# A change to a kernel

A Trainium2 kernel in raw Bass. Each change is traced through the code before it is run; then its result is given, and at the end why.

## The inputs

The reference program's inputs, by name, type and shape:

~~~text
x: float32 [3125, 256]
src: int32 [50000]
dst: int32 [50000]
edge_attr_64: float32 [50000, 64]
L0_gnn_W1: float32 [256, 256]
L0_gnn_b1: float32 [256]
L0_gnn_W2: float32 [256, 256]
L0_gnn_b2: float32 [256]
L0_gnn_W3: float32 [256, 256]
L0_gnn_b3: float32 [256]
L1_gnn_Wv: float32 [256, 256]
L1_gnn_bv: float32 [256]
L1_gnn_wq: float32 [256]
L1_gnn_bq: float32 []
L1_gnn_wk: float32 [256]
L1_gnn_bk: float32 []
L2_gnn_eps: float32 []
L2_gnn_ee_w1: float32 [64, 256]
L2_gnn_ee_b1: float32 [256]
L2_gnn_ee_w2: float32 [256, 256]
L2_gnn_ee_b2: float32 [256]
L2_gnn_w1: float32 [256, 1024]
L2_gnn_b1: float32 [1024]
L2_gnn_g1: float32 [1024]
L2_gnn_be1: float32 [1024]
L2_gnn_w2: float32 [1024, 1024]
L2_gnn_b2: float32 [1024]
L2_gnn_g2: float32 [1024]
L2_gnn_be2: float32 [1024]
L2_gnn_w3: float32 [1024, 256]
L2_gnn_b3: float32 [256]
L2_gnn_bn_g: float32 [256]
L2_gnn_bn_b: float32 [256]
L3_gnn_W1: float32 [256, 256]
L3_gnn_a1_src: float32 [256]
L3_gnn_a1_dst: float32 [256]
L3_gnn_b1: float32 [256]
L3_gnn_W2: float32 [256, 256]
L3_gnn_a2_src: float32 [256]
L3_gnn_a2_dst: float32 [256]
L3_gnn_b2: float32 [256]
~~~

## The kernel

This version passes the check below. Parts that the changes do not touch are left out, as marked.

~~~python
import numpy as np
from contextlib import ExitStack
import concourse.bass as bass
from concourse import mybir
F32 = mybir.dt.float32
F16 = mybir.dt.float16
BF16 = mybir.dt.bfloat16
I32 = mybir.dt.int32
U16 = mybir.dt.uint16
ALU = mybir.AluOpType
ACT = mybir.ActivationFunctionType
AX = mybir.AxisListType
N, D, E, EDIM, HID = 3125, 256, 50000, 64, 1024
P = 125
NB = N // P
NPAIR = E // (2 * P)
PAD = 128
LO = 2048.0
BIG = 1e30
LN_EPS = 1e-5
SLOPE = 0.2
# ... lines 22 to 30 stand in the diff
def sb_of(nc, ctx):
    return lambda name, shape, dt: ctx.enter_context(nc.sbuf_tensor(name, shape, dt))
def sem_of(nc, ctx):
    def sem(name):
        TAKEN.append(nc.alloc_semaphore(name))
        return TAKEN[-1]
    return sem
def recycle(nc):
    nc.clear_and_free_semaphores(TAKEN)
    TAKEN.clear()
    nc.all_engine_barrier()
def row_bcast(vec, parts, n):
    return bass.AP(vec.tensor, vec.offset, [[0, parts], [1, n]])
# ... lines 44 to 82 stand in the diff
                sp.dma_start(k.windows_dram, lohi_i[:]).then_inc(s_out, 16)
                sp.dma_start(k.place_dram, place_i[:].rearrange("b h a -> b (h a)")).then_inc(s_out, 16)
                sp.dma_start(k.base_dram, base[:].rearrange("b h a -> b (h a)")).then_inc(s_out, 16)
# ... lines 86 to 213 stand in the diff
                             else k.windows[0:1, bass.ds(b * 3 + n, 1)])
        def window_regs(eng, name):
            regs = [eng.alloc_register(f"{name}_window_{n}") for n in ("lo", "hi", "passes")]
            next_window(eng, regs, 0)
            return regs
        def window(eng, regs, b):
            lo = eng.snap(regs[0], min_val=0, max_val=NPAIR - 1)
            hi = eng.snap(regs[1], min_val=1, max_val=NPAIR)
# ... lines 222 to 239 stand in the diff
                for half in range(2):
                    sp.dma_start(w_in[half * EDIM:(half + 1) * EDIM, 0, :], ee_w1).then_inc(s_w, 16)
                sp.wait_ge(s_set, 1)
                for row in (B_HI, B_LO):
                    sp.dma_start(w_in[row:row + 1, 1, :], ee_b1[None, :]).then_inc(s_w, 16)
                regs = window_regs(sp, "sp")
                done = sp.alloc_register("sp_pairs")
                sp.reg_mov(done, 0)
                def bring(first):
                    t = sp.snap(done)
                    sp.wait_ge(s_flo, t + 1)
                    sp.wait_ge(s_fhi, t * 2 + 2)
                    sp.wait_ge(s_ea, t * 16 + 16)
                    sp.dma_start(ea[:, bass.ds(t % 2, 1)].rearrange("p a e -> p (a e)"),
                                 eaT[:, bass.ds(first, 2 * P)]).then_inc(s_ea, 16)
                    sp.reg_add(done, done, 1)
                with sp.Fori(0, NB) as b:
                    lo, hi, passes = window(sp, regs, b)
# ... lines 258 to 264 stand in the diff
                sp.sem_inc(s_seen, 1)
# ... lines 266 to 272 stand in the diff
                def body(b, more):
                    pool.wait_ge(s_out_a, b * 2 + 4)
                    pool.wait_ge(s_out_v, b * 2 + 4)
                    pool.sem_inc(s_seen, 1)
                    pool.dma_start(dram(k.a_dram, b), a_out[:]).then_inc(s_store, 16)
# ... lines 278 to 284 stand in the diff
                    if more:
                        pool.wait_ge(s_table, b * 32 + 64)
                        pool.sem_inc(s_tabled, 1)
                    pool.wait_ge(s_masks, b + 1)
                    pool.sem_inc(s_seen, 1)
                    pool.dma_start(dram(k.m_dram, b), m_out[:]).then_inc(s_mstore, 16)
                    pool.wait_ge(s_mstore, b * 16 + 16)
                    pool.sem_inc(s_mfree, 1)
                with pool.Fori(0, NB - 2) as b:
                    body(b, True)
                for b in range(NB - 2, NB):
                    body(b, False)
                pool.wait_ge(s_x, 16)
            @block.vector
            def _(dve):
# ... lines 300 to 309 stand in the diff
                dve.drain()
                dve.tensor_tensor(w_in[0:EDIM, 0, :], w_in[0:EDIM, 0, :], w_hi[0:EDIM], ALU.subtract)
                dve.tensor_copy(w_low[EDIM:128], w_in[EDIM:128, 1, :])
                dve.drain()
                dve.tensor_scalar(w_low[0:EDIM], w_in[0:EDIM, 0, :], LO, None, ALU.mult)
                dve.tensor_tensor(w_in[B_LO:B_LO + 1, 1, :], w_in[B_LO:B_LO + 1, 1, :], w_low[B_LO:B_LO + 1], ALU.subtract)
# ... lines 316 to 319 left out
                done = dve.alloc_register("dve_pairs")
                dve.reg_mov(done, 0)
                def low_features(t, n):
                    dve.wait_ge(s_fhi, t * 2 + (6 + 2 * n))
                    dve.scalar_tensor_tensor(pair_of(f_hilo[EDIM:128], t + n), slot_of(ea[EDIM:128], t + n), SCALE,
                                             pair_of(f_hilo[EDIM:128], t + n), ALU.mult, ALU.subtract).then_inc(s_flo, 1)
                def masks(b):
                    dve.wait_ge(s_out_a, b * 2 + 4)
                    dve.wait_ge(s_out_v, b * 2 + 4)
                    dve.wait_ge(s_mfree, b + 1)
                    dve.tensor_scalar(m_out[:], a_out[:], 0.0, -BIG, ALU.is_equal, ALU.mult)
# ... lines 331 to 375 stand in the diff
                with dve.Fori(FIRST_HIGH, NB) as b:
                    body(b, "high")
                masks(NB - 1)
            @block.scalar
            def _(act):
                act.preload_act_table(ACT.Relu)
                act.wait_ge(s_set, 2)
                regs = window_regs(act, "act")
# ... lines 384 to 391 stand in the diff
                    act.activation(pair_of(f_low[0:EDIM], t + n), slot_of(ea[0:EDIM], t + n), ACT.Copy,
                                   scale=SCALE / LO).then_inc(s_fhi, 1)
                def body(b, first=False):
                    lo, hi, passes = window(act, regs, b)
# ... lines 396 to 405 stand in the diff
                    act.wait_ge(s_free, b + 1)
# ... lines 407 to 440 stand in the diff
                        mm = pe.matmul(mlp[:, i], one_of(f_low, t + n, i), w_low[0:B_LO + 1], start=False, stop=True,
                                       skip_group_check=True)
# ... lines 443 to 449 stand in the diff
                        if bank == 0 or bank == 2:
                            pe.wait_ge(s_out_a, b * 2 + (1 + bank // 2))
                        if bank == 4 or bank == 6:
# ... lines 453 to 483 stand in the diff
                    body(b)
def in_steps(eng, step, tail):
    for i in range(GB):
        step(i, i)
    with eng.Fori(1, NG) as it:
# ... lines 489 to 492 left out
def at(s, lag, first=0):
    return not isinstance(s, int) or first <= s - lag < NB
# ... lines 495 to 505 left out
        sb, sem = sb_of(nc, ctx), sem_of(nc, ctx)
# ... lines 507 to 547 left out
        self.passes = 0
# ... lines 549 to 551 left out
def stage_aggregate(nc, k, name, ring, last_pass, parts, finish, w, bias, out_parts=None, rb1=None, eps=None):
    gin = finish == "gin"
    with ExitStack() as ctx:
        sb0, sem0 = sb_of(nc, ctx), sem_of(nc, ctx)
        sb = lambda n, s, d: sb0(f"{name}_{n}", s, d)
        sem = lambda n: sem0(f"{name}_{n}")
        a_ring = ring.tile
        before = ring.passes * NG * 16
# ... lines 560 to 580 left out
        with nc.Block() as block:
            @block.sync
            def _(sp):
                sp.dma_start(wt[:], w.rearrange("(h p) n -> p h n", h=2)).then_inc(s_w, 16)
                sp.dma_start(brow[:], row_bcast(bias, P, D)).then_inc(s_w, 16)
                if gin:
                    sp.dma_start(rb1row[:], row_bcast(rb1, P, D)).then_inc(s_w, 16)
                    sp.dma_start(eps1[:], row_bcast(eps, P, 1)).then_inc(s_w, 16)
# ... lines 589 to 591 left out
                with sp.Fori(1, NG) as it:
                    for i in range(GB):
# ... lines 594 to 596 left out
                        if gin:
                            sp.wait_ge(s_er, it * GB + (i - GB + 1))
                            sp.dma_start(e_in[:, i, :], k.e_dram[bass.ds(b, 1)].rearrange("a p n -> (a p) n")).then_inc(s_e[i], 16)
# ... lines 600 to 604 left out
            def _(pe):
                pe.wait_ge(s_w, 16 * nw)
                def step(s, i, it=None):
                    if at(s, 0):
                        pe.wait_ge(ring.loaded[i], before + 16 if it is None else it * 16 + (before + 16))
                        bank = BANK3[i]
# ... lines 611 to 624 left out
                    if at(s, 2):
# ... lines 626 to 629 left out
                        for h in range(2):
                            mm = pe.matmul(ps_y, zt[:, j, h, :], wt[:, h, :], start=(h == 0), stop=(h == 1))
# ... lines 632 to 718 left out
def stage_project(nc, k, name, mx, source, norm, w, bias, wq, wk, bq=None, bk=None):
    with ExitStack() as ctx:
        sb0, sem0 = sb_of(nc, ctx), sem_of(nc, ctx)
        sb = lambda n, s, d: sb0(f"{name}_{n}", s, d)
        sem = lambda n: sem0(f"{name}_{n}")
# ... lines 724 to 728 left out
        base = sb("base", [P, 2], F32)
        shift = sb("shift", [P, NB], F32)
# ... lines 731 to 738 left out
        with nc.Block() as block:
# ... lines 740 to 773 left out
            def _(pe):
                pe.wait_ge(s_wt, 1)
                def step(s, i):
# ... lines 777 to 782 left out
                    if at(s, 1):
# ... lines 784 to 787 left out
                        for h in range(2):
                            mm = pe.matmul(ps_y[BANK3[j]], xt[:, j, h, :], wt[:, h, :], start=(h == 0), stop=(h == 1))
# ... lines 790 to 866 left out
        sem = lambda n: sem_of(nc, ctx)(f"{name}_{n}")
# ... lines 868 to 899 left out
def stage_attention(nc, k, name, mx, finish, bias=None):
# ... lines 901 to 903 left out
    with ExitStack() as ctx:
        sb0, sem0 = sb_of(nc, ctx), sem_of(nc, ctx)
        sb = lambda n, s, d: sb0(f"{name}_{n}", s, d)
        sem = lambda n: sem0(f"{name}_{n}")
# ... lines 908 to 914 left out
        diag = sb("diag", [P, 2, GB, P], F32)
        ones = sb("ones", [P, P], F32)
# ... lines 917 to 923 left out
        s_w, s_qmax, s_tr, s_diag, s_bc, s_r, s_e, s_x, s_p, s_pv, s_out, s_set = (sem(v) for v in (
            "w", "qmax", "tr", "diag", "bc", "r", "e", "x", "p", "pv", "out", "set"))
# ... lines 926 to 943 left out
        with nc.Block() as block:
# ... lines 945 to 1089 left out
            def _(pe):
# ... lines 1091 to 1106 left out
                def body(g, first, last):
                    for c in range(NB):
                        pe.wait_ge(s_p, g * NB + (c + 1))
                        for j in range(GB):
                            if c == 0 and not first:
                                pe.wait_ge(s_out, (g - 1) * GB + (j + 1))
                            mm = pe.matmul(k.ps[0:P, j, 0:D + 1], p[:, p_slot(c), j, :], k.h[:, c, :],
# ... lines 1114 to 1122 left out
def stage_mlp(nc, k, w):
    KH = HID // 128
    US, WS = 16.0, 64.0
    W2_SLOTS = 4
    with ExitStack() as ctx:
        sb, sem = sb_of(nc, ctx), sem_of(nc, ctx)
# ... lines 1129 to 1133 left out
        rows = sb("m_rows", [P, 2, HID], F32)
# ... lines 1135 to 1148 left out
        s_w, s_in, s_tr0, s_ht = sem("m_w"), sem("m_in"), sem("m_tr0"), sem("m_ht")
# ... lines 1150 to 1169 left out
        with nc.Block() as block:
            @block.gpsimd
            def _(pool):
                pool.memset(others[:], 1.0)
                pool.drain()
                pool.affine_select(out=others[:], in_=others[:], compare_op=ALU.not_equal, fill=0.0, base=0,
                                   pattern=[[-1, P]], channel_multiplier=1)
# ... lines 1177 to 1215 left out
            def _(pe):
# ... lines 1217 to 1222 left out
                def first(b, begin=False):
# ... lines 1224 to 1226 left out
                    for n in range(2):
                        for c in range(2):
                            mm = pe.matmul(ps_m[0][:, n, :], ht[:, c, :], w1[:, c, n * 512:(n + 1) * 512],
# ... lines 1230 to 1244 left out
                def second_low(b, n):
                    for c in range(KH):
                        if n == 0 and c % 4 == 0:
                            pe.wait_ge(s_ulo, b * 2 + (c // 4 + 1))
                        mm = pe.matmul(ps_m[1][:, n, :], ut_lo[:, c, :], w2_hi[:, c, n * 512:(n + 1) * 512],
                                       start=False, stop=(c == KH - 1), skip_group_check=True)
                    mm.then_inc(s_mm[1], 1)
                def third(b):
                    for c in range(KH):
                        pe.wait_ge(s_ut[1], b * KH + (c + 1))
                        mm = pe.matmul(ps_3, ut[:, 1, c, :], w3[:, c, :], start=(c == 0), stop=(c == KH - 1))
# ... lines 1256 to 1261 left out
                def part(b, begin, end):
# ... lines 1263 to 1287 left out
            def _(act):
# ... lines 1289 to 1314 left out
                def part(b, begin, end):
# ... lines 1316 to 1340 left out
            def _(dve):
# ... lines 1342 to 1348 left out
                def add_bias(l, b, halves, begin=False):
                    many = len(halves)
# ... lines 1351 to 1356 left out
                    part = slice(halves[0] * 512, (halves[-1] + 1) * 512)
# ... lines 1358 to 1370 left out
                def bring(b, begin=False):
                    if not begin:
                        dve.wait_ge(s_tr0, b)
                    dve.tensor_scalar(hin[:], blk(k.y, b), 1.0, None, ALU.mult).then_inc(s_in, 1)
# ... lines 1375 to 1393 left out
                def low(b):
                    for m in range(2):
                        half = slice(m * 4, (m + 1) * 4)
                        dve.wait_ge(s_ut[0], b * KH + 4 * (m + 1))
                        dve.tensor_tensor(ut_lo[:, half], ut[:, 0, half], ut_hi[:, half],
                                          ALU.subtract).then_inc(s_ulo, 1)
                def before():
# ... lines 1401 to 1406 left out
                    for c in range(KH):
                        dve.wait_ge(s_whi, c + 1)
                        dve.scalar_tensor_tensor(w2_lo[:, c], w2_in[:, c % W2_SLOTS], WS, w2_hi[:, c], ALU.mult,
                                                 ALU.subtract).then_inc(s_wlo, 1)
                def part(b, begin, end):
# ... lines 1412 to 1423 left out
                blocks(dve, before, part)
                add_bias(1, NB - 1, (1,), begin=True)
                factors(1, NB - 1)
                out(NB - 1)
def stage_last(nc, k, out):
    with ExitStack() as ctx:
        sem = sem_of(nc, ctx)
        s_var, s_root, s_norm, s_store = sem("o_var"), sem("o_root"), sem("o_norm"), sem("o_store")
        rows = out.rearrange("(b p) d -> p b d", p=P)
        with nc.Block() as block:
# ... lines 1434 to 1445 left out
            def _(sp):
                for n in range(NG):
                    sp.wait_ge(s_norm, n + 1)
                    sp.dma_start(rows[:, n * GB:(n + 1) * GB], groups_of(k.xs)[n]).then_inc(s_store, 16)
                sp.wait_ge(s_store, 16 * NG)
def program(nc, ins, outs):
    TAKEN.clear()
    with ExitStack() as ctx:
        sb = sb_of(nc, ctx)
        k = Core()
        k.ps = ctx.enter_context(nc.psum_tensor("ps", [128, 8, 512], F32))
        k.ident = sb("ident", [128, 128], F32)
        k.ident16 = sb("ident16", [P, P], F16)
        k.windows = sb("windows", [1, 3 * (NB + 1)], I32)
        k.deg, k.deg1, k.dinv, k.dinv_lo, k.rstd, k.mean, k.q, k.kk, k.q_slope = (sb(v, [P, NB], F32) for v in (
            "deg", "deg1", "dinv", "dinv_lo", "rstd", "mean", "q", "kk", "q_slope"))
        k.xs = sb("xs", [P, NB, D], F32)
# ... lines 1463 to 1482 stand in the diff
            sbg = sb_of(nc, gcn)
            pa, pb = sbg("parts_a", [P, NB, 2 * D], F16), sbg("parts_b", [P, NB, 2 * D], F16)
            ring = Ring(nc, gcn, "a_ring")
            stage_first_split(nc, k, ring, pa)
            stage_aggregate(nc, k, "g1", ring, False, pa, "gcn", ins["W1T"], ins["L0_gnn_b1"], out_parts=pb)
# ... lines 1488 to 1497 left out
        with ExitStack() as gin:
            pa = sb_of(nc, gin)("parts_c", [P, NB, 2 * D], F16)
# ... lines 1500 to 1518 left out
_AS_THEY_ARE = ("x", "dst", "L0_gnn_b1", "L0_gnn_b2", "L0_gnn_b3", "L1_gnn_Wv", "L1_gnn_bv", "L1_gnn_wq", "L1_gnn_bq",
# ... lines 1520 to 1539 left out
~~~

## The check

Each version is built for the chip and then run in the instruction-level simulator with its race detector on. The run must end, and the outputs must be finite and agree with the reference within bounds. A version can fail by a data race, a semaphore race, a deadlock, NaN or inf, wrong values, a read of memory that it has not written, or a refusal by the build. The simulator fills memory that was never written with NaN and refuses most reads of bytes that still belong to an earlier tile. The race detector takes semaphore waits and drains, with what follows from them, as order. Queue order serves between TensorE's matmuls and transposes, except in the row-tile case below; on another engine it does not order a compute instruction's write after an earlier compute instruction's read, whatever the distance. It also counts as data races, when nothing orders them, two engines on one PSUM bank and 32-partition quadrant, reads included; two matmuls from different row tiles of one tiling mode into one bank and quadrant; and two Pool instructions in which different Q7 cores both read or both write the same 16 partitions, the cores being counted from each operand's start partition. A wait on an engine's compute instruction covers its earlier compute instructions. Most reads of SBUF or PSUM bytes last written under another tensor's name are refused, padding included.

## Change 1, to the kernel above

~~~diff
--- before.py
+++ after.py
@@ -22,9 +22,9 @@
 GB = 5
 NG = NB // GB
 CENTER = 1562
-W, ROW, PASSES = 42, 126, 3
+UNIT, W, LAST, PASSES = 10, 30, 10, 5
 KEY, FIRST_HIGH = 2600, 13
-MID, MAGIC, LOT = 62, 1.5 * 2 ** 23, 10
+MID, MAGIC = 62, 1.5 * 2 ** 23
 TAKEN = []
 class Core:
     pass
@@ -44,39 +44,37 @@
 def stage_windows(nc, k, dst, srcT, dstT):
     with ExitStack() as ctx:
         sb, sem = sb_of(nc, ctx), sem_of(nc, ctx)
-        H = NPAIR // 2
-        pairs_i = sb("pairs_i", [H, 2, 2 * P], I32)
-        pairs = sb("pairs", [H, 2, 2 * P], F32)
-        ext = sb("ext", [H, 4], F32)
-        diag = sb("diag", [H, 4, H], F32)
+        H, A = NPAIR // 2, 4
+        tiles_i = sb("tiles_i", [H, A, P], I32)
+        tiles = sb("tiles", [H, A, P], F32)
+        ext = sb("ext", [H, 2, A], F32)
+        diag = sb("diag", [H, 2, A, H], F32)
         ones = sb("ones_w", [H, NB], F32)
         blk_lo = sb("blk_lo", [NB, 1], F32)
         blk_hi = sb("blk_hi", [NB, 1], F32)
         blk_end = sb("blk_end", [NB, 1], F32)
-        pair_id = sb("pair_id", [NB, 2, H], F32)
-        meets = sb("meets", [NB, 2, H], F32)
-        begin = sb("begin", [NB, 2, H], F32)
-        end = sb("end", [NB, 2, H], F32)
-        cand = sb("cand", [NB, 2, 2, H], F32)
+        pair_id = sb("pair_id", [NB, A, H], F32)
+        meets = sb("meets", [NB, A, H], F32)
+        begin = sb("begin", [NB, A, H], F32)
+        end = sb("end", [NB, A, H], F32)
+        cand = sb("cand", [NB, 2, A, H], F32)
         wide = sb("wide", [NB, 1], F32)
         fits = sb("fits", [NB, 1], F32)
         lohi = sb("lohi", [NB, 3], F32)
         lohi_i = sb("lohi_i", [NB, 3], I32)
-        place_i = sb("place_i", [NB, H, 2], I32)
-        base = sb("base_w", [NB, H, 2], F32)
+        place_i = sb("place_i", [NB, H, A], I32)
+        base = sb("base_w", [NB, H, A], F32)
         ids_i = sb("ids_i", [P, 2, 2 * NPAIR], I32)
         src_f = sb("src_f", [P, 2 * NPAIR], F32)
         high = sb("src_high", [P, 2 * NPAIR], F32)
-        low = sb("src_low", [P, 2 * NPAIR], F16)
         cut = sb("dst_cut", [P, 2, 2 * NPAIR], F32)
-        lo_iota = sb("lo_iota", [P, PAD], F16)
         s_in, s_tab, s_diag, s_row, s_win, s_out, s_ids = (sem(x) for x in (
             "w_in", "w_tables", "w_diag", "w_rows", "w_windows", "w_out", "w_ids"))
-        rows = k.ps[0:NB, 0, 0:4 * H].rearrange("p (s h) -> p s h", s=4)
+        rows = k.ps[0:NB, 0:2, 0:A * H].rearrange("p s (a h) -> p s a h", a=A)
         with nc.Block() as block:
             @block.sync
             def _(sp):
-                sp.dma_start(pairs_i[:], dst.rearrange("(p a e) -> p a e", a=2, e=2 * P)).then_inc(s_in, 16)
+                sp.dma_start(tiles_i[:], dst.rearrange("(h a e) -> h a e", a=A, e=P)).then_inc(s_in, 16)
                 sp.dma_start(ids_i[:, 0], srcT).then_inc(s_ids, 16)
                 sp.dma_start(ids_i[:, 1], dstT).then_inc(s_ids, 16)
                 sp.wait_ge(s_win, 1)
@@ -86,128 +84,139 @@
                 sp.wait_ge(s_out, 48)
                 sp.dma_start(k.windows[:, 0:3 * NB], k.windows_dram.rearrange("b s -> (b s)")[None, :]).then_inc(s_out, 16)
                 sp.dma_start(k.place[:, 0, :], k.place_dram[0:1]).then_inc(s_out, 16)
-                sp.dma_start(k.base[:, 0, :], row_bcast(k.base_dram[0], P, NPAIR)).then_inc(s_out, 16)
+                sp.dma_start(k.base[:, 0, :], row_bcast(k.base_dram[0], P, 2 * NPAIR)).then_inc(s_out, 16)
                 sp.wait_ge(s_out, 48 + 3 * 16)
             @block.gpsimd
             def _(pool):
-                pool.iota(k.t_iota[:], pattern=[[KEY, NB], [1, W]], base=0, channel_multiplier=0,
-                          allow_small_or_imprecise_dtypes=True)
-                pool.iota(lo_iota[:], pattern=[[1, PAD]], base=-MID, channel_multiplier=0,
-                          allow_small_or_imprecise_dtypes=True)
-                pool.iota(k.dst_iota[:], pattern=[[1, P]], base=0, channel_multiplier=0,
-                          allow_small_or_imprecise_dtypes=True)
+                pool.memset(k.ident[:], 0.0)
+                pool.drain()
+                pool.affine_select(out=k.ident[:], in_=k.ident[:], compare_op=ALU.not_equal, fill=1.0, base=0,
+                                   pattern=[[-1, 128]], channel_multiplier=1)
                 pool.iota(blk_lo[:], pattern=[[0, 1]], base=0, channel_multiplier=P,
                           allow_small_or_imprecise_dtypes=True)
                 pool.iota(blk_hi[:], pattern=[[0, 1]], base=P, channel_multiplier=P,
                           allow_small_or_imprecise_dtypes=True)
                 pool.iota(blk_end[:], pattern=[[0, 1]], base=P - 1, channel_multiplier=P,
                           allow_small_or_imprecise_dtypes=True)
-                pool.iota(pair_id[:], pattern=[[1, 2], [2, H]], base=1, channel_multiplier=0,
+                pool.iota(pair_id[:], pattern=[[1, 2], [0, 2], [2, H]], base=1, channel_multiplier=0,
                           allow_small_or_imprecise_dtypes=True)
-                pool.memset(k.ident[:], 0.0)
-                pool.drain()
-                pool.affine_select(out=k.ident[:], in_=k.ident[:], compare_op=ALU.not_equal, fill=1.0, base=0,
-                                   pattern=[[-1, 128]], channel_multiplier=1)
                 pool.drain().then_inc(s_tab, 1)
+                pool.iota(k.low_iota[:], pattern=[[1, PAD]], base=-MID, channel_multiplier=0,
+                          allow_small_or_imprecise_dtypes=True)
+                pool.iota(k.dst_iota[:], pattern=[[1, P]], base=0, channel_multiplier=0,
+                          allow_small_or_imprecise_dtypes=True)
+                pool.iota(k.t_iota[:, 0:PASSES - 1], pattern=[[W, PASSES - 1], [1, W], [KEY, NB]], base=0, channel_multiplier=0,
+                          allow_small_or_imprecise_dtypes=True)
+                pool.iota(k.t_iota[:, PASSES - 1, 0:W - UNIT], pattern=[[0, W - UNIT], [0, NB]], base=65535, channel_multiplier=0,
+                          allow_small_or_imprecise_dtypes=True)
+                pool.iota(k.t_iota[:, PASSES - 1, W - UNIT:W], pattern=[[1, UNIT], [KEY, NB]], base=W * (PASSES - 1),
+                          channel_multiplier=0, allow_small_or_imprecise_dtypes=True)
+                pool.iota(k.shift[:, 0:PASSES - 1], pattern=[[W // UNIT, PASSES - 1]], base=0, channel_multiplier=0)
+                pool.iota(k.shift[:, PASSES - 1:PASSES], pattern=[[0, 1]], base=LAST, channel_multiplier=0)
             @block.vector
             def _(dve):
-                def low_ones(tiles):
-                    for n in tiles:
-                        part = slice(n * LOT, (n + 1) * LOT)
-                        dve.tensor_tensor(k.lo_hot[:, part, :], lo_iota[:].unsqueeze(1).to_broadcast([P, LOT, PAD]),
-                                          low[:, part].unsqueeze(2).to_broadcast([P, LOT, PAD]), ALU.is_equal)
+                def whole(out, x, many):
+                    dve.tensor_scalar(out, x, (many - 1) / -2.0, 1.0 / many, ALU.add, ALU.mult)
+                    dve.drain()
+                    dve.tensor_scalar(out, out, MAGIC, None, ALU.add)
+                    dve.drain()
+                    dve.tensor_scalar(out, out, MAGIC, None, ALU.subtract)
                 dve.memset(ones[:], 1.0)
                 dve.memset(k.windows[:, 3 * NB:], 0)
                 dve.wait_ge(s_in, 16)
-                dve.tensor_copy(pairs[:], pairs_i[:])
-                dve.drain()
-                dve.tensor_reduce(ext[:, 0:2], pairs[:], AX.X, ALU.min)
-                dve.tensor_reduce(ext[:, 2:4], pairs[:], AX.X, ALU.max)
+                dve.tensor_copy(tiles[:], tiles_i[:])
+                dve.drain()
+                dve.tensor_reduce(ext[:, 0], tiles[:], AX.X, ALU.min)
+                dve.tensor_reduce(ext[:, 1], tiles[:], AX.X, ALU.max)
                 dve.wait_ge(s_tab, 1)
                 dve.tensor_copy(k.ident16[:], k.ident[0:P, 0:P])
                 dve.drain()
-                for s in range(4):
-                    dve.tensor_scalar(diag[:, s, :], k.ident[0:H, 0:H], ext[:, s:s + 1], None, ALU.mult)
+                for s in range(2):
+                    for a in range(A):
+                        dve.tensor_scalar(diag[:, s, a, :], k.ident[0:H, 0:H], ext[:, s, a:a + 1], None, ALU.mult)
                 dve.drain().then_inc(s_diag, 1)
                 dve.wait_ge(s_ids, 32)
-                dve.tensor_scalar(src_f[:], ids_i[:, 0], float(-MID), None, ALU.add)
+                dve.tensor_scalar(src_f[:], ids_i[:, 0], 1.0, None, ALU.mult)
                 dve.tensor_scalar(k.dst_f[:], ids_i[:, 1], float(-CENTER), None, ALU.add)
                 dve.tensor_scalar(cut[:, 0], ids_i[:, 1], 2000.0, None, ALU.min)
                 dve.tensor_scalar(cut[:, 1], ids_i[:, 1], 1000.0, None, ALU.max)
                 dve.drain()
-                dve.tensor_scalar(high[:], src_f[:], 1.0 / P, MAGIC, ALU.mult, ALU.add)
-                dve.drain()
-                dve.tensor_scalar(high[:], high[:], MAGIC, None, ALU.subtract)
-                dve.drain()
-                dve.scalar_tensor_tensor(low[:], high[:], float(-P), src_f[:], ALU.mult, ALU.add)
+                whole(high[:], src_f[:], P)
+                dve.tensor_scalar(src_f[:], src_f[:], float(-MID), None, ALU.add)
+                dve.drain()
+                dve.scalar_tensor_tensor(k.low[:], high[:], float(-P), src_f[:], ALU.mult, ALU.add)
                 for n in range(2):
                     dve.scalar_tensor_tensor(k.key[:, n], high[:], float(KEY), cut[:, n], ALU.mult, ALU.add)
-                dve.drain()
                 dve.wait_ge(s_row, 1)
-                dve.tensor_scalar(meets[:], rows[:, 2:4, :], blk_lo[:, 0:1], None, ALU.is_ge)
-                dve.tensor_scalar(begin[:], rows[:, 0:2, :], blk_lo[:, 0:1], blk_lo[:, 0:1], ALU.max, ALU.subtract)
-                dve.tensor_scalar(end[:], rows[:, 2:4, :], blk_end[:, 0:1], blk_lo[:, 0:1], ALU.min, ALU.subtract)
-                dve.drain()
-                dve.scalar_tensor_tensor(meets[:], rows[:, 0:2, :], blk_hi[:, 0:1], meets[:], ALU.is_lt, ALU.mult)
-                dve.scalar_tensor_tensor(end[:], end[:], 0.5 - W, begin[:], ALU.add, ALU.is_gt)
-                dve.drain()
+                dve.tensor_scalar(meets[:], rows[:, 1], blk_lo[:, 0:1], None, ALU.is_ge)
+                dve.tensor_scalar(begin[:], rows[:, 0], blk_lo[:, 0:1], blk_lo[:, 0:1], ALU.max, ALU.subtract)
+                dve.tensor_scalar(end[:], rows[:, 1], blk_end[:, 0:1], blk_lo[:, 0:1], ALU.min, ALU.subtract)
+                dve.drain()
+                dve.scalar_tensor_tensor(meets[:], rows[:, 0], blk_hi[:, 0:1], meets[:], ALU.is_lt, ALU.mult)
+                whole(begin[:], begin[:], UNIT)
+                whole(end[:], end[:], UNIT)
+                dve.drain()
+                dve.tensor_scalar(begin[:], begin[:], float(LAST), None, ALU.min)
                 dve.scalar_tensor_tensor(cand[:, 0], pair_id[:], float(NPAIR + 1), meets[:], ALU.subtract, ALU.mult)
                 dve.tensor_tensor(cand[:, 1], pair_id[:], meets[:], ALU.mult)
-                dve.tensor_tensor(end[:], end[:], meets[:], ALU.mult)
-                dve.drain()
+                dve.drain()
+                dve.scalar_tensor_tensor(end[:], end[:], 0.5 - W // UNIT, begin[:], ALU.add, ALU.is_gt)
                 dve.tensor_reduce(lohi[:, 0:1], cand[:, 0], AX.XY, ALU.min)
                 dve.tensor_reduce(lohi[:, 1:2], cand[:, 1], AX.XY, ALU.max)
+                dve.drain()
+                dve.tensor_tensor(end[:], end[:], meets[:], ALU.mult)
+                dve.drain()
                 dve.tensor_reduce(wide[:], end[:], AX.XY, ALU.max)
-                dve.drain()
                 dve.tensor_scalar(lohi[:, 0:1], lohi[:, 0:1], float(NPAIR), float(NPAIR - 1), ALU.add, ALU.min)
+                dve.drain()
                 dve.tensor_scalar(fits[:], wide[:], -1.0, 1.0, ALU.mult, ALU.add)
                 dve.tensor_scalar(lohi[:, 2:3], wide[:], float(PASSES - 1), 1.0, ALU.mult, ALU.add)
-                dve.drain()
                 dve.scalar_tensor_tensor(lohi[:, 1:2], lohi[:, 0:1], 1.0, lohi[:, 1:2], ALU.add, ALU.max)
-                dve.tensor_scalar(begin[:], begin[:], float(ROW - W), fits[:, 0:1], ALU.min, ALU.mult)
+                dve.drain()
+                dve.tensor_scalar(begin[:], begin[:], fits[:, 0:1], None, ALU.mult)
                 dve.drain()
                 dve.tensor_copy(lohi_i[:], lohi[:])
                 dve.tensor_copy(place_i[:].rearrange("b h a -> b a h"), begin[:])
-                dve.tensor_scalar(base[:].rearrange("b h a -> b a h"), begin[:], blk_lo[:, 0:1], None, ALU.add)
+                dve.tensor_scalar(base[:].rearrange("b h a -> b a h"), begin[:], float(UNIT), blk_lo[:, 0:1], ALU.mult, ALU.add)
                 dve.drain().then_inc(s_win, 1)
-                low_ones(range(2 * NPAIR // LOT))
             @block.tensor
             def _(pe):
                 pe.wait_ge(s_diag, 1)
-                for s in range(4):
-                    mm = pe.matmul(rows[:, s, :], ones[:, :], diag[:, s, :], start=(s == 0), stop=True,
-                                   skip_group_check=True)
+                for s in range(2):
+                    for a in range(A):
+                        mm = pe.matmul(rows[:, s, a, :], ones[:, :], diag[:, s, a, :], start=(a == 0), stop=True,
+                                       skip_group_check=True)
                 mm.then_inc(s_row, 1)
 def stage_edges(nc, k, eaT, ee_w1, ee_b1, x):
     SCALE = 16.0
     B_HI, B_LO = EDIM, 96
     with ExitStack() as ctx:
         sb, sem = sb_of(nc, ctx), sem_of(nc, ctx)
-        dst_row = sb("dst_row", [P, P], F16)
-        dst_blk = sb("dst_blk", [P, P], F16)
-        marks = sb("marks", [P, 2, 2, NB, W], F16)
-        dst_hot = sb("dst_hot", [P, 2, 2, P], F16)
+        dst_row = sb("dst_row", [P, PASSES, P], F16)
+        marks = sb("marks", [P, 2, 2, W * NB], F16)
+        low_hot = sb("low_hot", [P, 2, 2, PAD], F16)
+        dst_hot = sb("dst_hot", [P, 2, P], F32)
         ea = sb("ea", [128, 2, 2 * P], F32)
         f_hilo = sb("f_hilo", [128, 2, 2, P], F16)
         f_low = sb("f_low", [B_LO + 1, 2, 2, P], F16)
         w_in = sb("w_in_e", [128, 2, D], F32)
         w_hi = sb("w_hi_e", [128, D], F16)
         w_low = sb("w_low_e", [128, D], F16)
-        r_hi = sb("r_hi", [P, 2, 2, D + 1], F16)
-        r_lo = sb("r_lo", [P, 2, 2, D], F16)
+        r = sb("r_e", [P, 2, 2, D + 1], F32)
         zero = sb("zero_e", [P, 512], F16)
         a_out = sb("a_out", [128, N], F16)
         m_out = sb("m_out", [128, N], BF16)
         e_out = sb("e_out", [P, D], F32)
         s_w, s_set, s_store, s_mstore = (sem(x) for x in ("e_w", "e_set", "e_store", "e_mstore"))
-        s_ea, s_fhi, s_flo, s_mlp, s_rhi, s_rlo, s_marks, s_used, s_acc, s_out_a, s_out_v, s_free, s_masks, s_mfree = (
-            sem(x) for x in ("e_ea", "e_fhi", "e_flo", "e_mlp", "e_rhi", "e_rlo", "e_marks", "e_used", "e_acc", "e_out_a",
+        s_ea, s_fhi, s_flo, s_mlp, s_r, s_hot, s_marks, s_used, s_acc, s_out_a, s_out_v, s_free, s_masks, s_mfree = (
+            sem(x) for x in ("e_ea", "e_fhi", "e_flo", "e_mlp", "e_r", "e_hot", "e_marks", "e_used", "e_acc", "e_out_a",
                              "e_out_v", "e_free", "e_masks", "e_mfree"))
         s_table, s_tabled = sem("e_table"), sem("e_tabled")
         s_seen, s_ready = sem("e_seen"), sem("e_ready")
         s_x = sem("e_x")
+        units = k.ps[:].rearrange("p b (u n) -> p (b u) n", u=2)
         mlp = k.ps[0:P, 7, :].rearrange("p (i f) -> p i f", i=2)
-        esum = k.ps[0:P, 6, 128:128 + D + 1]
+        esum = k.ps[0:P, 6, 254:254 + D + 1]
         def next_window(eng, regs, b):
             for n, reg in enumerate(regs):
                 eng.reg_load(reg, k.windows[0:1, 3 * b + n:3 * b + n + 1] if isinstance(b, int)
@@ -222,18 +231,20 @@
             passes = eng.snap(regs[2], min_val=1, max_val=PASSES)
             next_window(eng, regs, b + 1)
             return lo, hi, passes
+        def one_of(tile, t, i):
+            return tile[:, bass.ds(t % 2, 1), i, :].rearrange("p a e -> p (a e)")
         def slot_of(tile, t):
             return tile[:, bass.ds(t % 2, 1)].rearrange("p a (i e) -> p (a i) e", i=2)
         def pair_of(tile, t):
             return tile[:, bass.ds(t % 2, 1)].rearrange("p a i e -> p (a i) e")
-        def one_of(tile, t, i):
-            return tile[:, bass.ds(t % 2, 1), i, :].rearrange("p a e -> p (a e)")
-        def marks_of(t, i):
-            return marks[:, bass.ds(t % 2, 1), i].rearrange("p a c n -> p (a c) n")
         def dram(t, b):
             return t[b] if isinstance(b, int) else t[bass.ds(b, 1)].rearrange("a p n -> (a p) n")
         def table_row(tile, b):
             return tile[:, b % 2, :] if isinstance(b, int) else tile[:, bass.ds(b % 2, 1), :].rearrange("p a n -> p (a n)")
+        def by_chunk(first, many):
+            return (a_out[:].rearrange("p (c n) -> p c n", c=NB)[:, :, first * UNIT:(first + many) * UNIT].rearrange(
+                        "p c (u d) -> p c u d", u=many),
+                    units[:, first:first + many, 0:UNIT * NB].rearrange("p u (d c) -> p c u d", c=NB))
         with nc.Block() as block:
             @block.sync
             def _(sp):
@@ -258,7 +269,7 @@
                     with sp.Fori(0, passes):
                         with sp.Fori(lo, hi) as j:
                             bring(j * (2 * P))
-                with sp.Fori(0, 2) as n:
+                with sp.Fori(0, 1) as n:
                     bring(n * (2 * P))
                 t = sp.snap(done)
                 sp.wait_ge(s_ea, t * 16 + 16)
@@ -266,7 +277,7 @@
             @block.gpsimd
             def _(pool):
                 pool.dma_start(k.place[:, 1, :], k.place_dram[1:2]).then_inc(s_table, 16)
-                pool.dma_start(k.base[:, 1, :], row_bcast(k.base_dram[1], P, NPAIR)).then_inc(s_table, 16)
+                pool.dma_start(k.base[:, 1, :], row_bcast(k.base_dram[1], P, 2 * NPAIR)).then_inc(s_table, 16)
                 pool.dma_start(k.xs[:], x.rearrange("(b p) d -> p b d", p=P)).then_inc(s_x, 16)
                 pool.wait_ge(s_table, 32)
                 pool.sem_inc(s_tabled, 1)
@@ -278,7 +289,7 @@
                     pool.dma_start(dram(k.e_dram, b), e_out[:]).then_inc(s_store, 16)
                     if more:
                         pool.dma_start(table_row(k.place, b), k.place_dram[bass.ds(b + 2, 1)]).then_inc(s_table, 16)
-                        pool.dma_start(table_row(k.base, b), k.base_dram[bass.ds(b + 2, 1)].to_broadcast([P, NPAIR])
+                        pool.dma_start(table_row(k.base, b), k.base_dram[bass.ds(b + 2, 1)].to_broadcast([P, 2 * NPAIR])
                                        ).then_inc(s_table, 16)
                     pool.wait_ge(s_store, b * 32 + 32)
                     pool.sem_inc(s_free, 1)
@@ -300,10 +311,11 @@
                 dve.memset(w_in[EDIM:128, 1, :], 0.0)
                 dve.drain().then_inc(s_set, 1)
                 dve.memset(zero[:], 0.0)
-                dve.memset(r_hi[:, :, :, D:D + 1], 1.0)
+                dve.memset(r[:, :, :, D:D + 1], 1.0)
                 dve.memset(f_low[B_HI:B_LO], 1.0)
                 dve.memset(f_low[B_LO:B_LO + 1], 1.0 / LO)
-                dve.tensor_scalar(dst_row[:], k.dst_iota[0:P], float(-CENTER), None, ALU.add)
+                dve.memset(dst_row[:, 1:], -9999.0)
+                dve.tensor_scalar(dst_row[:, 0], k.dst_iota[0:P], float(-CENTER), None, ALU.add)
                 dve.wait_ge(s_w, 64)
                 dve.tensor_copy(w_hi[:], w_in[:, 0, :])
                 dve.tensor_scalar(w_in[EDIM:128, 1, :], w_in[EDIM:128, 1, :], SCALE, None, ALU.mult)
@@ -331,45 +343,40 @@
                     dve.drain().then_inc(s_masks, 1)
                 def body(b, half):
                     lo, hi, passes = window(dve, regs, b)
-                    if half != "begin":
-                        dve.wait_ge(s_tabled, b)
-                    dve.tensor_scalar(dst_blk[:], dst_row[:], 1.0, None, ALU.mult)
-                    dve.tensor_scalar(dst_row[:], dst_row[:], float(P), None, ALU.add)
-                    dve.drain()
-                    with dve.Fori(0, passes):
+                    with dve.Fori(0, passes) as n:
                         with dve.Fori(lo, hi) as j:
                             t = dve.snap(done)
-                            base = table_row(k.base, b)[:, bass.ds(j, 1)]
+                            if half != "begin":
+                                dve.wait_ge(s_tabled, b)
                             dve.wait_ge(s_used, t + 1)
-                            dve.wait_ge(s_acc, t + 1)
                             for i in range(2):
-                                dve.tensor_scalar(one_of(dst_hot, t, i), dst_blk[:], k.dst_f[:, bass.ds(j * 2 + i, 1)], None,
-                                                  ALU.is_equal)
-                                dve.tensor_scalar(marks_of(t, i), k.t_iota[:], base,
-                                                  k.key[:, int(half == "high"), bass.ds(j * 2 + i, 1)], ALU.add,
-                                                  ALU.is_equal).then_inc(s_marks, 1)
-                            dve.wait_ge(s_rhi, t + 1)
-                            dve.scalar_tensor_tensor(pair_of(r_lo, t), mlp[:], 0.0, pair_of(r_hi, t)[:, :, 0:D], ALU.max,
-                                                     ALU.subtract).then_inc(s_rlo, 1)
-                            low_features(t, 2)
+                                tile = bass.ds(j * 2 + i, 1)
+                                dve.tensor_scalar(one_of(low_hot, t, i), k.low_iota[:], k.low[:, tile], None, ALU.is_equal)
+                                dve.tensor_scalar(one_of(marks, t, i),
+                                                  k.t_iota[:, bass.ds(n, 1)].rearrange("p a w c -> p (a w c)"),
+                                                  table_row(k.base, b)[:, tile],
+                                                  k.key[:, int(half == "high"), tile], ALU.add, ALU.is_equal).then_inc(s_marks, 1)
+                            low_features(t, 1)
+                            dve.wait_ge(s_acc, t + 2)
+                            for i in range(2):
+                                hot = dve.tensor_scalar(dst_hot[:, i, :],
+                                                        dst_row[:, bass.ds(n, 1), :].rearrange("p a e -> p (a e)"),
+                                                        k.dst_f[:, bass.ds(j * 2 + i, 1)], None, ALU.is_equal)
+                            hot.then_inc(s_hot, 1)
                             dve.reg_add(done, done, 1)
-                        dve.drain()
-                        dve.tensor_scalar(dst_blk[:], dst_blk[:], 4000.0, None, ALU.add)
-                        dve.tensor_scalar(table_row(k.base, b), table_row(k.base, b), float(W), None, ALU.add)
-                        dve.drain()
+                    dve.drain()
+                    dve.tensor_scalar(dst_row[:, 0], dst_row[:, 0], float(P), None, ALU.add)
                     if half != "begin":
                         masks(b - 1)
                     dve.wait_ge(s_free, b + 1)
                     t = dve.snap(done)
                     dve.wait_ge(s_acc, t + 2)
-                    dve.tensor_copy(a_out[:, 16 * P:24 * P].rearrange("p (k c n) -> p k c n", k=2, c=4),
-                                    k.ps[:, 4:6, 0:4 * ROW].rearrange("p k (c n) -> p k c n", c=4)[:, :, :, 0:P]
-                                    ).then_inc(s_out_v, 1)
-                    dve.tensor_copy(a_out[:, 24 * P:], k.ps[:, 6, 0:P])
+                    dve.tensor_copy(*by_chunk(8, 4)).then_inc(s_out_v, 1)
+                    dve.tensor_copy(a_out[:].rearrange("p (c n) -> p c n", c=NB)[:, :, 12 * UNIT:],
+                                    units[:, 12, 0:5 * NB].rearrange("p (d c) -> p c d", c=NB))
                     dve.tensor_copy(col(k.deg, b), esum[:, D:D + 1])
                     dve.tensor_scalar(e_out[:], esum[:, 0:D], 1.0 / SCALE, None, ALU.mult).then_inc(s_out_v, 1)
-                for n in range(2):
-                    low_features(dve.snap(done), n)
+                low_features(dve.snap(done), 0)
                 body(0, "begin")
                 with dve.Fori(1, FIRST_HIGH) as b:
                     body(b, "low")
@@ -384,8 +391,8 @@
                 done = act.alloc_register("act_pairs")
                 act.reg_mov(done, 0)
                 def high_features(t, n):
-                    if n == 2:
-                        act.wait_ge(s_mlp, t + 2)
+                    if n == 1:
+                        act.wait_ge(s_mlp, t + 1)
                     act.wait_ge(s_ea, t * 16 + (32 + 16 * n))
                     act.sem_inc(s_ready, 1)
                     act.activation(pair_of(f_hilo, t + n), slot_of(ea, t + n), ACT.Copy, scale=SCALE).then_inc(s_fhi, 1)
@@ -396,10 +403,10 @@
                     with act.Fori(0, passes):
                         with act.Fori(lo, hi) as j:
                             t = act.snap(done)
+                            high_features(t, 1)
                             act.wait_ge(s_acc, t + 1)
                             act.wait_ge(s_mlp, t + 2)
-                            act.activation(pair_of(r_hi, t)[:, :, 0:D], mlp[:], ACT.Relu).then_inc(s_rhi, 1)
-                            high_features(t, 2)
+                            act.activation(pair_of(r, t)[:, :, 0:D], mlp[:], ACT.Relu).then_inc(s_r, 1)
                             act.reg_add(done, done, 1)
                     if not first:
                         act.wait_ge(s_masks, b)
@@ -407,34 +414,33 @@
                     t = act.snap(done)
                     act.wait_ge(s_acc, t + 2)
                     for m in range(2):
-                        act.copy(a_out[:, 8 * m * P:8 * (m + 1) * P].rearrange("p (k c n) -> p k c n", k=2, c=4),
-                                 k.ps[:, 2 * m:2 * m + 2, 0:4 * ROW].rearrange("p k (c n) -> p k c n", c=4)[:, :, :, 0:P]
-                                 ).then_inc(s_out_a, 1)
-                for n in range(2):
-                    high_features(act.snap(done), n)
+                        act.copy(*by_chunk(4 * m, 4)).then_inc(s_out_a, 1)
+                high_features(act.snap(done), 0)
                 body(0, first=True)
                 with act.Fori(1, NB) as b:
                     body(b)
             @block.tensor
             def _(pe):
                 pe.sem_inc(s_mlp, 1)
+                pe.sem_inc(s_fhi, 4)
+                pe.sem_inc(s_flo, 2)
                 pe.sem_inc(s_used, 2)
                 pe.sem_inc(s_acc, 2)
                 pe.sem_inc(s_out_a, 2)
                 pe.sem_inc(s_out_v, 2)
-                pe.sem_inc(s_flo, 2)
                 pe.sem_inc(s_ea, 16)
-                pe.sem_inc(s_fhi, 4)
                 pe.sem_inc(s_free, 1)
                 pe.sem_inc(s_mfree, 1)
                 pe.wait_ge(s_set, 2)
                 regs = window_regs(pe, "pe")
                 done = pe.alloc_register("pe_pairs")
                 pe.reg_mov(done, 0)
-                place_reg = pe.alloc_register("pe_place")
+                places = [pe.alloc_register(f"pe_place{i}") for i in range(2)]
                 shift = pe.alloc_register("pe_shift")
                 def edge_mlp(t, n):
                     pe.wait_ge(s_flo, t + (3 + n))
+                    if n == 1:
+                        pe.wait_ge(s_r, t + 1)
                     for i in range(2):
                         pe.matmul(mlp[:, i], one_of(f_hilo, t + n, i), w_hi[:], start=True, stop=False,
                                   skip_group_check=True)
@@ -443,7 +449,6 @@
                     mm.then_inc(s_mlp, 1)
                 def body(b, begin=False):
                     lo, hi, passes = window(pe, regs, b)
-                    pe.reg_mov(shift, 0)
                     if not begin:
                         pe.wait_ge(s_tabled, b)
                     for bank in range(7):
@@ -453,31 +458,29 @@
                             pe.wait_ge(s_out_v, b * 2 + (bank // 2 - 1))
                         pe.matmul(k.ps[:, bank, :], zero[:, 0:128], zero[:], start=True, stop=True,
                                   skip_group_check=True)
-                    with pe.Fori(0, passes):
+                    with pe.Fori(0, passes) as n:
+                        pe.reg_load(shift, k.shift[0:1, bass.ds(n, 1)])
                         with pe.Fori(lo, hi) as j:
                             t = pe.snap(done)
-                            pe.reg_load(place_reg, table_row(k.place, b)[:, bass.ds(j, 1)])
-                            pe.reg_add(place_reg, place_reg, shift)
-                            place = pe.snap(place_reg, min_val=0, max_val=ROW - W)
                             for i in range(2):
+                                pe.reg_load(places[i], table_row(k.place, b)[:, bass.ds(j * 2 + i, 1)])
+                                pe.reg_add(places[i], places[i], shift)
+                            for i in range(2):
+                                place = pe.snap(places[i], min_val=0, max_val=LAST)
                                 pe.wait_ge(s_marks, t * 2 + (i + 1))
-                                hot = k.lo_hot[:, bass.ds(j * 2 + i, 1), :].rearrange("p a n -> p (a n)")
-                                for bank in range(7):
-                                    c0, c1 = 4 * bank, min(4 * bank + 4, NB)
-                                    out = k.ps[:, bank, 0:(c1 - c0) * ROW].rearrange("p (c n) -> p c n", n=ROW)
-                                    mm = pe.matmul(out[:, :, bass.ds(place, W)], hot, marks_of(t, i)[:, c0:c1, :], start=False,
+                                for u in range(W // UNIT):
+                                    mm = pe.matmul(units[:, bass.ds(place + u, 1), 0:UNIT * NB].rearrange("p a n -> p (a n)"),
+                                                   one_of(low_hot, t, i),
+                                                   one_of(marks, t, i)[:, u * UNIT * NB:(u + 1) * UNIT * NB], start=False,
                                                    stop=False, skip_group_check=True)
                             mm.then_inc(s_used, 1)
-                            pe.wait_ge(s_rlo, t + 1)
                             edge_mlp(t, 1)
+                            pe.wait_ge(s_hot, t + 1)
                             for i in range(2):
-                                pe.matmul(esum, one_of(dst_hot, t, i), one_of(r_hi, t, i), start=False, stop=False,
-                                          skip_group_check=True)
-                                mm = pe.matmul(esum[:, 0:D], one_of(dst_hot, t, i), one_of(r_lo, t, i), start=False,
-                                               stop=False, skip_group_check=True)
+                                mm = pe.matmul(esum, dst_hot[:, i, :], one_of(r, t, i), start=False, stop=False,
+                                               skip_group_check=True)
                             mm.then_inc(s_acc, 1)
                             pe.reg_add(done, done, 1)
-                        pe.reg_add(shift, shift, W)
                 edge_mlp(pe.snap(done), 0)
                 body(0, begin=True)
                 with pe.Fori(1, NB) as b:
@@ -1463,20 +1466,22 @@
         k.stats = sb("stats", [P, NB, 6], F32)
         k.mv = sb("mv", [P, NB, 2], F32)
         k.windows_dram = nc.dram_tensor("windows_dram", (NB, 3), I32).ap()
-        k.place_dram = nc.dram_tensor("place_dram", (NB, NPAIR), I32).ap()
-        k.base_dram = nc.dram_tensor("base_dram", (NB, NPAIR), F32).ap()
+        k.place_dram = nc.dram_tensor("place_dram", (NB, 2 * NPAIR), I32).ap()
+        k.base_dram = nc.dram_tensor("base_dram", (NB, 2 * NPAIR), F32).ap()
         k.a_dram = nc.dram_tensor("a_dram", (NB, 128, N), F16).ap()
         k.m_dram = nc.dram_tensor("m_dram", (NB, 128, N), BF16).ap()
         k.e_dram = nc.dram_tensor("e_dram", (NB, P, D), F32).ap()
         with ExitStack() as early:
             sbe = sb_of(nc, early)
-            k.lo_hot = sbe("lo_hot", [P, 2 * NPAIR, PAD], F16)
-            k.t_iota = sbe("t_iota", [P, NB, W], U16)
+            k.low_iota = sbe("low_iota", [P, PAD], F16)
+            k.low = sbe("low", [P, 2 * NPAIR], F32)
+            k.t_iota = sbe("t_iota", [P, PASSES, W, NB], U16)
             k.key = sbe("key", [P, 2, 2 * NPAIR], F32)
             k.dst_f = sbe("dst_f", [P, 2 * NPAIR], F32)
             k.dst_iota = sbe("dst_iota", [128, P], F32)
-            k.place = sbe("place", [1, 2, NPAIR], I32)
-            k.base = sbe("base", [P, 2, NPAIR], F32)
+            k.shift = sbe("shift", [1, PASSES], I32)
+            k.place = sbe("place", [1, 2, 2 * NPAIR], I32)
+            k.base = sbe("base", [P, 2, 2 * NPAIR], F32)
             stage_windows(nc, k, ins["dst"], ins["srcT"], ins["dstT"])
             stage_edges(nc, k, ins["eaT"], ins["L2_gnn_ee_w1"], ins["L2_gnn_ee_b1"], ins["x"])
         with ExitStack() as gcn:
~~~

### Trace

1. The hunks in order.
- Constants: `UNIT, W, LAST, PASSES = 10, 30, 10, 5`; `LOT` goes.
- `stage_windows`: per-tile tables (`A = 4`), `rows` over PSUM banks 0 and 1, floor by `whole`, new iotas; `lo_hot` goes.
- `stage_edges` tensors: `dst_row` gets a pass dimension, `low_hot` is per pair, `dst_hot` and `r` are F32; `s_r`, `s_hot` are new; `units` are half banks; `esum` moves to bank 6 columns 254:511.
- SP and Pool: one extra `bring`, tables of 400.
- DVE: marks by pass `n`, `dst_hot` after `s_acc`, `dst_row` advanced after the loops.
- ACT: features one ahead, one Relu into `r`. PE: unit matmuls, F32 `esum`.
- `program`: tables resized.

2. Tile geometry. H = 100 and 100·4·125 = 50000, so `(h a e)` is exact and tile id = 4h+a. Its pair is 2h + a//2; pattern `[[1,2],[0,2],[2,H]]` with base 1 gives 1 + a//2 + 2h. It has three dims against two free dims of the output, but 400 elements on both sides. `place_i` flattened `(h a)` gives 4h+a, read as `j*2+i`. These match.

3. Floor. `whole(x,10)`: x=0 gives -0.45, x=9 gives 0.45, x=10 gives 0.55, so 0, 0, 1. For 125 the limits are ±0.496. MAGIC has spacing 1. `high` is right, and `low = src-62-125*high` lies in [-62,62], inside `low_iota` -62..65.

4. Hazards in the DVE table code. Is `src_f` overwritten while `whole` reads it? Only its first instruction reads it, and two drains follow. Is `begin` clipped while still read? A drain precedes the clip, and another precedes `end` reading it. `lohi[:,0:1]` is written by the reduce, changed after a drain, then read after another. The removed drain after `key` matters only to the next block. `rows` is read after `s_row`, one PSUM input per instruction. Closed.

5. PSUM for `rows`. Each bank takes four fp32 matmuls of 100 columns, `start` only at a=0; a=1..3 find clear bits and overwrite. The Trainium skill's page on PSUM says this of disjoint columns. `ones` and `diag` precede the drain that raises `s_diag`.

6. Windows and passes. `end-2.5 > begin` is true from a unit gap of 3, so up to three units fit in one pass. `begin` is clipped to 10, covering units 10..12. For a wide block place = 0 and shift = 0,3,6,9,10. Passes 0..3 cover 0..119. Pass 4 has 65535 for units 10 and 11 and 120..129 for unit 12, hence no double count. The largest key is 24·2600+3124 = 65524, below 65535. Can a neighbouring chunk match? Low blocks have t at most 1500+129 against cuts in [0,2000]; high blocks t at most 3129 against 2600+1000. No. Local values 125..129 land in unit 12 columns 125:250, which the output copy skips (`0:5*NB`).

7. PSUM bounds. Place+u is at most 12, bank 6 columns 0:250; `esum` ends at 511. Units 2k and 2k+1 begin at columns 0 and 256, 250 wide, so no matmul leaves its bank. The zero matmul with `start=True` sets all 512 columns in four quadrants first, so later `start=False` adds.

8. Output copies. `by_chunk(0,4)` is banks 0 and 1, `(4,4)` banks 2 and 3, `(8,4)` banks 4 and 5; unit 12 and `esum` are bank 6. PE waits `s_out_a` b*2+1, +2 and `s_out_v` b*2+1, +2 for exactly those. The index is column d*25+c to c*125+10u+d on both sides. ACT writes columns c·125+0..79 and DVE 80..124: interleaved but disjoint. Patterns have three free dims.

9. Feature pipeline, t=0. `bring(0)` and `bring(1)` pass on the initial `s_fhi` 4, `s_flo` 2. ACT makes features 0, DVE `low_features(.,0)` waits 6 = 4+2. PE `edge_mlp(0,0)` waits `s_flo` 3 and raises `s_mlp` to 2. ACT makes features 1 (`s_mlp` 1, `s_ea` 48), then Relu, `s_r` 1. PE `edge_mlp(0,1)` waits `s_flo` 4 and `s_r` 1, so `mlp` is free. DVE raises `s_hot` on the initial `s_acc` 2; PE accumulates. At t=1 `bring(2)` needs `s_flo` 3 and `s_fhi` 6, both there. No cycle. At a middle t, ACT overwrites feature slot t+1 after `s_mlp` t+1, meaning MLP t-1 done. At the end T+1 brings meet T+1 features.

10. Buffer reuse. `low_hot` and `marks`: `s_used` t+1 means pairs to t-2 are done. `r`: `s_acc` t+1, the same. Single `dst_hot`: `s_acc` t+2 means pair t-1 is done. Does PE see `r`? `s_r` t+1 is waited before `esum`, and column D's memset precedes `s_hot`'s instruction. The `mlp` bank is now read by ACT alone.

11. Semaphore starts. PE gives `s_fhi` and `s_flo` before `s_ea`; ACT's first increment needs `s_ea` 32, so it follows `s_fhi`'s initial one. `s_r` and `s_hot` have one incrementer each.

12. Tables. Pool refills row b%2 after both outputs of block b, which follow `s_acc`, hence the PE loads and DVE reads. `s_tabled` is b for block b: 1 from the first load, then one per refill. DVE no longer writes `k.base`, so moving that wait inward is harmless. `k.shift` and `t_iota` come after Pool's `s_tab` drain but are used only in the next Block, as `k.key` is.

13. `dst_row`. Pass 0 compares 125b+i-1562; other passes hold about -9999 and match nothing, so `esum` counts once. The add follows a drain, so write-after-read closes. Is the next read ordered? For b≥1 `masks(b-1)` drains after the add. After block 0 there is no `masks`. Its add at the end and the first `dst_hot` of block 1 have no drain between them; `s_acc` T+2, `s_used` T+1 and `s_fhi` 2T+8 all stem from earlier DVE work. Three output instructions, four marks instructions and a feature instruction intervene. The Trainium skill's page on VectorE measures this stale read only between consecutive operations and says one intervening op removes it. The check's distance-free clause names write after read, not read after write. The values are then right; a strict detector remains a risk.

14. Operands. F32 `dst_hot` by F32 `r`, 257 columns, is a legal fp32 matmul. Pointer scalars are all F32. The SBUF total falls, since `lo_hot` alone was 100 KiB per partition.

15. No certain fault was found. The riskiest access is the read of `dst_row[:, 0]` in block 1 after the undrained add; what closes it is the run of DVE instructions between, and from block 1 on the drain in `masks`. The next risks are the `pair_id` pattern and the interleaved `a_out` writes. The forecast is a pass.

Verdict before the run: it passes the check (chance of passing: 68 in 100).

### Result

The version failed with a data race.

~~~text
RaceCondition: Single-core race (core 0)
READ(dst_row) without proper synchronization with prior op WRITE(dst_row) which is DVE instruction #354, but this READ is only synchronized with DVE instructions through #353.
Prior Instruction I-581 : DVE TensorScalarPtr out=[dt.float16@dst_row_set:[[625, 125], [1, 125]]] in=[dt.float16@dst_row_set:[[625, 125], [1, 125]], 125] op0=AluOpType.add reverse0=False op1=AluOpType.bypass reverse1=False apply_transpose=False is_tensor_scalar_addr=False is_scalar_tensor_tensor=False is_tensor_tensor_scan=False negate_second_output=False 
Current Instruction I-733 : DVE TensorScalarPtr out=[dt.float32@dst_hot_set:[[250, 125], [1, 125]]] in=[dt.float16@dst_row_set:R[DVE_tmp_738][[625, 125], [1, 125]], dt.float32@dst_f_set:R[DVE_tmp_740][[400, 125], [1, 1]]] op0=AluOpType.is_equal reverse0=False op1=AluOpType.bypass reverse1=False apply_transpose=False is_tensor_scalar_addr=False is_scalar_tensor_tensor=False is_tensor_tensor_scan=False negate_second_output=False 
~~~

## Trying a fix

Step 13 found this pair: I-581, DVE #354, is block 0's `dst_row[:, 0]` add; I-733 is a later `dst_hot` read, ordered only through #353. Step 13 wrongly took intervening instructions as order. A drain after the add supplies it for every block.

~~~diff
--- before.py
+++ after.py
@@ -367,4 +367,5 @@
                     dve.drain()
                     dve.tensor_scalar(dst_row[:, 0], dst_row[:, 0], float(P), None, ALU.add)
+                    dve.drain()
                     if half != "begin":
                         masks(b - 1)
~~~

The new drain orders the `dst_row[:, 0]` add before each `dst_hot` read of the next block, and the drain already ahead of the add covers the reverse hazard. It touches no semaphore, count or memory, so no deadlock is added. A fault hidden behind this first stop remains possible, chiefly in the interleaved `a_out` writes or the numerical result, but the waits recounted there hold. Chance of passing: 84 in 100.

The patched version passed the check.

The run confirms that the missing order after the `dst_row` add was the only fault that this check saw; the patched version was not run on a chip. The patch cures it and keeps the whole change. From block 1 on, the drain in `masks(b - 1)` already covered the add, so the new one is needed only after block 0. A drain confined to `half == "begin"` should also serve, but no run tested that.

## Why change 1 failed

The deciding rule is the stated check: semaphore waits and drains, with what follows from them, make order, and between compute instructions queue order serves only for TensorE's matmuls and transposes, the row-tile case apart. Before change 1, the add of `float(P)` to `dst_row` was followed at once by `dve.drain()`, in every block.

On a chip likely nothing is harmed (not run). The Trainium skill's VectorE page measures the stale read between consecutive instructions and says one intervening DVE op removes it. Here four output instructions, four mark instructions and one feature instruction lie between. Page and message therefore differ on this distance.

The trace in hindsight. Step 13 reached the exact pair and kept it only as a risk, though the stated check already makes it a race. It wrote that "The check's distance-free clause names write after read, not read after write", and treated the silence on read after write as permission. The general sentence before that clause already settled it.

The step had itself said that `s_acc`, `s_used` and `s_fhi` stem from earlier DVE work. It left out `s_free` 1 and `s_tabled` 1, which do not follow the add either, and with them the proof of the race is complete. It then used a chip measurement to answer a question about the checker.

Step 13 also miscounted. `by_chunk(8, 4)`, the unit 12 copy, the `k.deg` copy and `e_out` are four output instructions, not three. Step 15 repeated the fault by naming "the run of DVE instructions between" as what closes the read. The patched version puts a drain there instead.

To carry over. When an update of a buffer carried across iterations is moved to the end of a loop body, find the drain or wait after it on the first iteration too, where a conditional helper holding the only drain may be skipped. Under this check, intervening DVE instructions do not replace it.
